# Group norm, top-2 expert MLP, then three multi-scale convolution layers

A Trainium2 kernel in raw Bass, and a series of changes to it. Each change is traced through the code, then its result is given.

`experts_part` normalises the tokens over groups, routes each to two of eight experts and runs the expert products in blocks of 128 rows. Rows and pad rows lie in the DRAM buffer `slots_x`, and weighted results are added into `acc` by indirect DMA. `conv_part` loads `acc` into `tokens` and runs three layers over two pairs of batches, stage `s = 2 * l + pair`. In each stage the tensor engine transposes eight 128-column chunks of `norm`, convolves and mixes two heads per chunk and transposes the results back, and the vector engine adds them into `tokens`. Within each part, the order between engines and DMAs comes from hand-written semaphore counts, such as `pads_in`, `taps_in`, `norm_step`, `back_done` and `summed`.

## The inputs

The reference program's inputs, by name, type and shape:

~~~text
x: float32 [4, 512, 16, 32]
L0_conv_gate_w: float32 [8, 512]
L0_conv_w1: float32 [8, 1024, 512]
L0_conv_w2: float32 [8, 512, 1024]
L0_conv_w3: float32 [8, 1024, 512]
L1_conv_w3: float32 [512, 1, 3]
L1_conv_w7: float32 [512, 1, 7]
L1_conv_w15: float32 [512, 1, 15]
L1_conv_w_mix: float32 [32, 96]
L2_conv_w3: float32 [512, 1, 3]
L2_conv_w7: float32 [512, 1, 7]
L2_conv_w15: float32 [512, 1, 15]
L2_conv_w_mix: float32 [32, 96]
L3_conv_w3: float32 [512, 1, 3]
L3_conv_w7: float32 [512, 1, 7]
L3_conv_w15: float32 [512, 1, 15]
L3_conv_w_mix: float32 [32, 96]
~~~

## The kernel

This version passes the check below. Parts that the changes do not touch are left out, as marked.

~~~python
import concourse.bass as bass
from concourse import mybir
from contextlib import ExitStack
P = 128
BATCH, SEQ, D, F, E = 4, 512, 512, 1024, 8
QUARTERS = SEQ // P
TILES = BATCH * QUARTERS
TOKENS = BATCH * SEQ
TOP_K = 2
KD = D // P
KF = F // P
GROUP = SEQ // 32
GROUP_LANES = GROUP // QUARTERS
EPS = 1e-5
MAX_BLOCKS = (TOP_K * TOKENS + E * (P - 1)) // P
STRIDE = 2
META = 4
ROW = D + META
LOW = -3.0e38
FREE = 1
LAYERS, HEADS, HD = 3, 16, 32
SCALES = (3, 7, 15)
HEAD_IN = len(SCALES) * HD
PHASES = QUARTERS
PAIR = 2
PT = PAIR * QUARTERS
LEAD = 4
CHUNK_STARTS = [0, 128, 256, 64, 192, 448, 384, 320]
CHUNKS = len(CHUNK_STARTS)
LATE_RUNS = [(128, 160), (288, 320), (448, 512)]
XW = D + 64
def head_place(h):
    start = HEAD_IN * h % D
    begin = start // P * P if start % P <= P - HEAD_IN else (start - 64) // P * P + 64
    return CHUNK_STARTS.index(begin), start - begin
def head_taps(h):
    return SCALES[min((HEAD_IN * h + HEAD_IN - 1) // D, 2)]
CHUNK_HEADS = [[h for h in range(HEADS) if head_place(h)[0] == c] for c in range(CHUNKS)]
ORDER = [h for hs in CHUNK_HEADS for h in hs]
MIX_AT, _at = {}, 0
for _h in range(HEADS):
    MIX_AT[_h] = _at
    _at += (head_taps(_h) + 2 * (PHASES - 1)) * HD
MIX_COLS = _at
TAPS = max(SCALES)
MIX_MAX = TAPS * HD
EARLY = 6
def build(nc, x, gate_wT, w13T, w2T, taps, mixT, out):
    f32, f32r, i32, u32 = mybir.dt.float32, mybir.dt.float32r, mybir.dt.int32, mybir.dt.uint32
    ALU, ACT, AX = mybir.AluOpType, mybir.ActivationFunctionType, mybir.AxisListType
    slots_x = nc.dram_tensor("slots_x", [(MAX_BLOCKS + 1 + E) * P, ROW], f32).ap()
    acc = nc.dram_tensor("acc", [TOKENS + P, D], f32).ap()
    with ExitStack() as ctx:
        def sb(name, shape):
            return ctx.enter_context(nc.sbuf_tensor(name, shape, f32))
        ident = sb("ident", [P, P])
        group_mean = sb("group_mean", [P, P])
        taps_sb = sb("taps_sb", [P, LAYERS + 1, HEADS, TAPS])
        mix_sb = sb("mix_sb", [P, LAYERS + 1, 2, HD])
        taps_in = ctx.enter_context(nc.semaphore("taps_in"))
        experts_part(nc, x, gate_wT, w13T, w2T, slots_x, acc, ident, group_mean, taps, mixT, taps_sb, mix_sb, taps_in)
        conv_part(nc, acc, out, ident, group_mean, taps_sb, mix_sb, taps_in)
def wait_apart(eng, semaphore, value, counter):
    eng.wait_ge(semaphore, value)
    eng.sem_inc(counter, 1)
def experts_part(nc, x, gate_wT, w13T, w2T, slots_x, acc, ident, group_mean, taps, mixT, taps_sb, mix_sb, taps_in):
    f32, f32r, i32, u32 = mybir.dt.float32, mybir.dt.float32r, mybir.dt.int32, mybir.dt.uint32
    ALU, ACT, AX = mybir.AluOpType, mybir.ActivationFunctionType, mybir.AxisListType
    x_rows = x.rearrange("b (p q) h w -> b p q (h w)", q=QUARTERS)
    with ExitStack() as ctx:
        def sb(name, shape, dt=f32):
            return ctx.enter_context(nc.sbuf_tensor(name, shape, dt))
        def ps(name, shape):
            return ctx.enter_context(nc.psum_tensor(name, shape, f32))
        def sem(name):
            return ctx.enter_context(nc.semaphore(name))
# ... lines 77 to 179 left out
        passed = sem("passed")
        block = ctx.enter_context(nc.Block(name="experts"))
        def load_w13(eng, e, k):
            eng.dma_start(w13_raw[:, k], w13T[bass.ds(e, 1), k].rearrange("o p t n -> (o p) t n"))\
               .then_inc(w13_in[k], 16)
        def load_w2(eng, e, half):
            k = slice(half * KF // 2, (half + 1) * KF // 2)
            eng.dma_start(w2_raw[:, k], w2T[bass.ds(e, 1), :, k].rearrange("o p t n -> (o p) t n"))\
               .then_inc(w2_in[half], 16)
        def last_block_of(eng, e):
            return eng.value_load(table[0:1, bass.ds(e, 1)], min_val=0, max_val=MAX_BLOCKS - 1)
        def all_blocks(eng, new_expert, body, after_first):
            def one_expert(e, first, last):
                if not isinstance(e, int):
                    new_expert(e, first)
                body(e, first, True)
                after_first(e, first)
                with eng.If(last > first):
                    with eng.Fori(first + 1, last + 1) as g:
                        body(e, g, False)
            one_expert(0, 0, last_block_of(eng, 0))
            with eng.Fori(1, E) as e:
                one_expert(e, last_block_of(eng, e - 1) + 1, last_block_of(eng, e))
        @block.sync
        def _(sp):
            for b in range(BATCH):
                sp.dma_start(rows[:, b * QUARTERS:(b + 1) * QUARTERS, 0:D], x_rows[b]).then_inc(x_in[b], 16)
            for k in range(KD):
                load_w13(sp, 0, k)
            for half in range(2):
                sp.wait_ge(xT_done, half + 1)
                load_w2(sp, 0, half)
            sp.wait_ge(row_in, 16)
            sp.wait_ge(pads_in, 16 * (E + 1))
            sp.dma_start(taps_sb[:, 0:LAYERS], taps).then_inc(taps_in, 16)
            sp.dma_start(mix_sb[:, 0:LAYERS], mixT).then_inc(taps_in, 16)
            with sp.Fori(1, E) as e:
                for k in range(KD):
                    sp.wait_ge(w13_ok, (e - 1) * KD + k + 1)
                    load_w13(sp, e, k)
                for half in range(2):
                    sp.wait_ge(w2_ok, (e - 1) * 2 + half + 1)
                    load_w2(sp, e, half)
        @block.gpsimd
        def _(pool):
            steps = [0]
            def step(ins):
                steps[0] += 1
                ins.then_inc(pool_step, 1)
                pool.wait_ge(pool_step, steps[0])
            step(nc.gpsimd.memset(ident[:, :], 0.0))
            step(nc.gpsimd.affine_select(out=ident[:, :], in_=ident[:, :], compare_op=ALU.not_equal, fill=1.0,
                                         base=0, pattern=[[-1, P]], channel_multiplier=1))
            step(nc.gpsimd.memset(group_mean[:, :], 1.0 / GROUP_LANES))
            blocks = group_mean[:, :].rearrange("p (a c) -> p a c", c=GROUP_LANES)
            step(nc.gpsimd.affine_select(out=blocks, in_=blocks, compare_op=ALU.is_ge, fill=0.0, base=0,
                                         pattern=[[-GROUP_LANES, P // GROUP_LANES], [0, GROUP_LANES]],
                                         channel_multiplier=1))
            step(nc.gpsimd.affine_select(out=blocks, in_=blocks, compare_op=ALU.is_ge, fill=0.0,
                                         base=GROUP_LANES - 1,
                                         pattern=[[GROUP_LANES, P // GROUP_LANES], [0, GROUP_LANES]],
                                         channel_multiplier=-1))
            nc.gpsimd.memset(ones, 1.0).then_inc(consts, 1)
            step(nc.gpsimd.memset(before, 1.0))
            step(nc.gpsimd.affine_select(out=before, in_=before, compare_op=ALU.is_ge, fill=0.0,
                                         base=-1, pattern=[[1, P]], channel_multiplier=-1))
            step(nc.gpsimd.memset(pad_row, 0.0))
            step(nc.gpsimd.memset(pad_row[:, D + 1:D + 2], -1.0))
            step(nc.gpsimd.iota(pad_id[:, :], pattern=[[0, 1]], base=TOKENS, channel_multiplier=1))
            step(nc.gpsimd.tensor_copy(pad_row[:, D:D + 1].bitcast(i32), pad_id[:, :]))
            step(nc.gpsimd.iota(ids[:, :].rearrange("p (b q) -> p b q", q=QUARTERS),
                                pattern=[[SEQ, BATCH], [1, QUARTERS]], base=0, channel_multiplier=QUARTERS))
            step(nc.gpsimd.iota(rev[:, :], pattern=[[-1, E]], base=E, channel_multiplier=0,
                                allow_small_or_imprecise_dtypes=True))
            step(nc.gpsimd.iota(thresholds[:, :], pattern=[[P, TILES - 1]], base=P, channel_multiplier=0,
                                allow_small_or_imprecise_dtypes=True))
# ... lines 256 to 262 left out
            nc.gpsimd.memset(restart[:, :, 0:1], 0.0).then_inc(consts, 1)
            pool.wait_ge(w13_in[KD - 1], 16)
            pool.dma_start(acc[0:TOKENS, :].rearrange("(p a) n -> p (a n)", p=P),
                           x.rearrange("b (p a) h w -> (b p) (a h w)", a=TOKENS // P)).then_inc(acc_ready, 16)
# ... lines 267 to 273 left out
            def pad(e):
                pool.indirect_dma_start(
                    out=slots_x[:, :], out_offset=bass.IndirectOffsetOnAxis(pad_slot_id[:, e:e + 1].bitcast(u32), 0),
                    in_=pad_row, in_offset=None).then_inc(pads_in, 16)
            pool.wait_ge(pad_slots_ready, 1)
            for e in range(3):
                pad(e)
            pool.wait_ge(scattered, 16 * TOP_K * TILES)
            pool.wait_ge(pads_in, 16 * 3)
            pool.dma_start(block_row[:, :], slots_x[2 * P:3 * P, 0:D]).then_inc(row_in, 16)
            for e in range(3, E + 1):
                pad(e)
            pool.wait_ge(pads_in, 16 * (E + 1))
            pool.wait_ge(acc_ready, 32)
            def add_block(g):
                wait_apart(pool, y_ok, g + 1 + FREE, passed)
                pool.indirect_dma_start(
                    out=acc[:, :], out_offset=bass.IndirectOffsetOnAxis(meta[:, 0:1].bitcast(u32), 0),
                    in_=y_row[:, 0:D], in_offset=None, compute_op=ALU.add).then_inc(added, 16)
                wait_apart(pool, added, 16 * (g + 1), passed)
            def weigh_block(g):
                pool.dma_start(meta[:, :], slots_x[bass.ds(g * P, P), D:ROW]).then_inc(meta_in, 16)
                wait_apart(pool, meta_in, 16 * (g + 1), passed)
                nc.gpsimd.tensor_scalar(weight[:, :], meta[:, 1:2], my_slot[:, :], meta[:, 3:4],
                                        ALU.is_equal, ALU.mult).then_inc(w_step, 1)
                wait_apart(pool, w_step, 2 * g + 1, passed)
                nc.gpsimd.tensor_scalar(my_slot[:, :], my_slot[:, :], float(P), None, ALU.add).then_inc(w_step, 1)
                nc.gpsimd.tensor_tensor(weight[:, :], weight[:, :], meta[:, 2:3], ALU.add).then_inc(weight_ok, 1)
                wait_apart(pool, w_step, 2 * g + 2, passed)
                wait_apart(pool, weight_ok, g + 1, passed)
            def body(e, g, first):
                if isinstance(g, int):
                    return
                with pool.If(g > 1):
                    pool.wait_ge(xT_done, g + 1)
                    pool.dma_start(block_row[:, :], slots_x[bass.ds((g + 1) * P, P), 0:D]).then_inc(row_in, 16)
                    add_block(g - 2)
                weigh_block(g - 1)
# ... lines 312 to 318 left out
        def _(act):
            act.sem_inc(y_ok, FREE)
            act.dma_start(gate_sb[:, :, :], gate_wT).then_inc(gate_in, 16)
            def root(b):
                act.wait_ge(rooted, 2 * b + 1)
                nc.scalar.activation(rstd[:, b, 1:2], rstd[:, b, 0:1], ACT.Sqrt).then_inc(rooted, 1)
            def copy_gate_xT(b):
                if b >= 2:
                    act.wait_ge(gate_done, b - 1)
                for k in range(KD):
                    act.wait_ge(gxT_ps, KD * b + k + 1)
                    nc.scalar.activation(gate_xT[:, b % 2, k, :], gate_banks[k], ACT.Copy).then_inc(gxT_sb, 1)
            def copy_logits_T(b):
                act.wait_ge(gate_done, b + 1)
                if b >= 2:
                    act.wait_ge(logits, b - 1)
                nc.scalar.activation(logits_T[:, b % 2, :], xT_ps[0:E, :], ACT.Copy).then_inc(logits_T_ok, 1)
# ... lines 336 to 343 left out
            def split_w13(e, g0):
                for k in range(KD):
                    act.wait_ge(w13_in[k], 16 * (e + 1))
                    if not isinstance(e, int):
                        act.wait_ge(up_done, g0 * KD + (k + 1 - KD))
                    nc.scalar.activation(w13_hi[:, k], w13_raw[:, k], ACT.Copy).then_inc(w13_hi_ok, 1)
            def split_w2(e, g0):
                if not isinstance(e, int):
                    act.wait_ge(down_done, g0 + FREE)
                for half in range(2):
                    act.wait_ge(w2_in[half], 16 * (e + 1))
                    k = slice(half * KF // 2, (half + 1) * KF // 2)
                    nc.scalar.activation(w2_hi[:, k], w2_raw[:, k], ACT.Copy).then_inc(w2_hi_ok, 1)
            def xT_high(g):
                act.wait_ge(xT_done, g + 1)
                nc.scalar.activation(xT_hi[:, :, :].rearrange("p a n -> p (a n)"), xT_ps[:, :], ACT.Copy).then_inc(xT_hi_ok, 1)
            def hT_high(g):
                act.wait_ge(hT_done, g + 1)
                act.wait_ge(down_done, g + FREE)
                nc.scalar.activation(hT_hi[:, :, :], hT_ps[:, :, :], ACT.Copy).then_inc(hT_hi_ok, 1)
            def weigh_y(g):
                act.wait_ge(down_done, g + 1 + FREE)
                act.wait_ge(weight_ok, g + 1)
                nc.scalar.activation(y_row[:, 0:D], y_ps[:, :], ACT.Copy, scale=weight[:, :]).then_inc(y_ok, 1)
            def body(e, g, first):
                if not isinstance(g, int):
                    with act.If(g > 1):
                        weigh_y(g - 2)
                    hT_high(g - 1)
                act.wait_ge(up_done, KD * (g + 1))
                if not isinstance(g, int):
                    act.wait_ge(hidden_ok, g)
                nc.scalar.activation(silu[:, :].rearrange("p (a n) -> p a n", a=2), gate_ps[:, :, :], ACT.Silu).then_inc(silu_ok, 1)
                xT_high(g + 1)
# ... lines 378 to 386 left out
        def _(dve):
            steps = [0]
            def step(ins):
                steps[0] += 1
                ins.then_inc(d_step, 1)
                dve.wait_ge(d_step, steps[0])
            def flush():
                dve.wait_ge(d_step, steps[0])
            def count(ins):
                steps[0] += 1
                ins.then_inc(d_step, 1)
            def lane_statistics(b):
                dve.wait_ge(x_in[b], 16)
                for q in range(QUARTERS):
                    count(nc.vector.bn_stats(bn[:, b, q, :], rows[:, b * QUARTERS + q, 0:D]))
                flush()
                nc.vector.bn_aggr(mv[:, b, :], bn[:, b, :, :].rearrange("p q s -> p (q s)")).then_inc(averaged, 1)
            def deviation(b):
                dve.wait_ge(stat_ps, 2 * b + 1)
                step(nc.vector.tensor_copy(gmv[:, b, :], up_ps[:, 0, 2 * b:2 * b + 2]))
                step(nc.vector.tensor_scalar(dev[:, b, 0:1], mv[:, b, 0:1], gmv[:, b, 0:1], None, ALU.subtract))
                nc.vector.tensor_tensor(dev[:, b, 1:2], dev[:, b, 0:1], dev[:, b, 0:1], ALU.mult).then_inc(centred, 1)
            def variance(b):
                dve.wait_ge(stat_ps, 2 * b + 2)
                nc.vector.tensor_scalar(rstd[:, b, 0:1], up_ps[:, 1, b:b + 1], gmv[:, b, 1:2], EPS, ALU.add, ALU.add).then_inc(rooted, 1)
            def normalise(b):
                dve.wait_ge(rooted, 2 * b + 2)
                step(nc.vector.reciprocal(rstd[:, b, 2:3], rstd[:, b, 1:2]))
                r = rows[:, b * QUARTERS:(b + 1) * QUARTERS, 0:D]
                nc.vector.tensor_scalar(r, r, gmv[:, b, 0:1], rstd[:, b, 2:3], ALU.subtract, ALU.mult).then_inc(normed, 1)
# ... lines 417 to 426 left out
            dve.wait_ge(consts, 2)
            dve.wait_ge(logits, BATCH)
            step(nc.vector.tensor_copy(lg[:, :, :].rearrange("p i e -> p (i e)"), y_ps[:, 0:TILES * E]))
            def pick(source, top, which, onehot):
                step(nc.vector.tensor_reduce(best[:, top, :], source, axis=AX.X, op=ALU.max))
                step(nc.vector.tensor_tensor(eq[:, :, :], source, best[:, top, :, None].to_broadcast(bc), ALU.is_equal))
                step(nc.vector.tensor_tensor(score[:, :, :], eq[:, :, :], rev[:, None, :].to_broadcast(bc), ALU.mult))
                step(nc.vector.tensor_reduce(best[:, which, :], score[:, :, :], axis=AX.X, op=ALU.max))
                step(nc.vector.tensor_tensor(onehot, score[:, :, :], best[:, which, :, None].to_broadcast(bc), ALU.is_equal))
# ... lines 436 to 478 left out
            def find_places(g, slots):
                nc.vector.tensor_tensor(place[:, g], slot_row[:, None, :].to_broadcast([P, TILES, P]),
                                        slots[:, :, None].to_broadcast([P, TILES, P]), ALU.is_equal).then_inc(place_ok, 1)
            step(nc.vector.tensor_tensor(best[:, 4, :], best[:, 6, :], best[:, 7, :], ALU.min))
            find_places(0, best[:, 4, :])
            def block_1_and_pads():
# ... lines 485 to 497 left out
                nc.vector.tensor_copy(pad_slot_id[:, :], pad_slot[:, 0, :]).then_inc(pad_slots_ready, 1)
            def split_w13(e, g0, chunks=range(KD)):
                for k in chunks:
                    dve.wait_ge(w13_hi_ok, KD * e + (k + 1))
                    nc.vector.tensor_tensor(w13_lo[:, k], w13_raw[:, k], w13_hi[:, k].bitcast(f32),
                                            ALU.subtract).then_inc(w13_ok, 1)
            def split_w2(e, g0):
                for half in range(2):
                    dve.wait_ge(w2_hi_ok, 2 * e + (half + 1))
                    k = slice(half * KF // 2, (half + 1) * KF // 2)
                    nc.vector.tensor_tensor(w2_lo[:, k], w2_raw[:, k], w2_hi[:, k].bitcast(f32),
                                            ALU.subtract).then_inc(w2_ok, 1)
            def xT_low(g):
                dve.wait_ge(xT_hi_ok, g + 1)
                nc.vector.tensor_tensor(xT_lo[:, :, :].rearrange("p a n -> p (a n)"), xT_ps[:, :],
                                        xT_hi[:, :, :].rearrange("p a n -> p (a n)").bitcast(f32), ALU.subtract).then_inc(xT_ok, 1)
            def hT_low(g):
                dve.wait_ge(hT_hi_ok, g + 1)
                nc.vector.tensor_tensor(hT_lo[:, :, :], hT_ps[:, :, :], hT_hi[:, :, :].bitcast(f32),
                                        ALU.subtract).then_inc(hT_ok, 1)
# ... lines 518 to 534 left out
        def _(pe):
            pe.sem_inc(down_done, FREE)
            pe.wait_ge(pool_step, 5)
            def group_means(b):
                pe.wait_ge(averaged, b + 1)
                nc.tensor.matmul(up_ps[:, 0, 2 * b:2 * b + 2], group_mean[:, :], mv[:, b, :], start=True, stop=True).then_inc(stat_ps, 1)
            def group_deviation(b):
                pe.wait_ge(centred, b + 1)
                nc.tensor.matmul(up_ps[:, 1, b:b + 1], group_mean[:, :], dev[:, b, 1:2], start=True, stop=True).then_inc(stat_ps, 1)
            def transpose_batch(b):
                pe.wait_ge(normed, b + 1)
                for k in range(KD):
                    if b:
                        pe.wait_ge(gxT_sb, KD * (b - 1) + k + 1)
                    for q in range(QUARTERS):
                        last = nc.tensor.transpose(gate_banks[k][:, q * P:(q + 1) * P],
                                                   rows[:, b * QUARTERS + q, k * P:(k + 1) * P], ident[:, :])
                    last.then_inc(gxT_ps, 1)
            def gate_product(b):
                if b:
                    pe.wait_ge(logits_T_ok, b)
                for k in range(KD):
                    pe.wait_ge(gxT_sb, KD * b + k + 1)
                    last = nc.tensor.matmul(xT_ps[0:E, :], gate_sb[:, k, :], gate_xT[:, b % 2, k, :],
                                            start=(k == 0), stop=(k == KD - 1))
                last.then_inc(gate_done, 1)
            def transpose_logits(b):
                pe.wait_ge(logits_T_ok, b + 1)
                for q in range(QUARTERS):
                    i = b * QUARTERS + q
                    last = nc.tensor.transpose(y_ps[:, i * E:(i + 1) * E], logits_T[:, b % 2, q * P:(q + 1) * P], ident[0:E, 0:E])
                last.then_inc(logits, 1)
            group_means(0)
            group_deviation(0)
# ... lines 569 to 587 left out
            end_0, first_1, end_1 = (
                pe.value_load(table[0:1, E + n:E + n + 1], min_val=0, max_val=TILES // STRIDE) for n in range(3))
            def gather(g, begin, end):
                pe.wait_ge(place_ok, g + 1)
                if g:
                    pe.wait_ge(xT_ok, g)
                def nothing(start):
                    return nc.tensor.matmul(xT_ps[:, :], rows[0:1, 0, 0:P], pad_row[0:1, 0:KD * P], start=start, stop=not start)
                def group_of_tiles(n):
                    for i in range(n * STRIDE, (n + 1) * STRIDE):
                        for k in range(KD):
                            nc.tensor.matmul(xT_ps[:, k * P:(k + 1) * P], rows[:, i, k * P:(k + 1) * P], place[:, g, i, :],
                                             start=False, stop=False)
# ... lines 601 to 609 left out
            def next_rows(g):
                pe.wait_ge(row_in, 16 * g)
                for k in range(KD):
                    last = nc.tensor.transpose(xT_ps[:, k * P:(k + 1) * P], block_row[:, k * P:(k + 1) * P], ident[:, :])
                last.then_inc(xT_done, 1)
            def down(g, w2_count):
                pe.wait_ge(y_ok, g + FREE)
                pe.wait_ge(w2_ok, w2_count)
                pe.wait_ge(hT_hi_ok, g + 1)
# ... lines 619 to 622 left out
                for k in range(KF):
                    last = nc.tensor.matmul(y_ps[:, :], hT_lo[:, k, :], w2_hi[:, k, :], start=False, stop=(k == KF - 1))
                last.then_inc(down_done, 1)
            def body(e, g, first):
                pe.wait_ge(xT_ok, g + 1)
                for k in range(KD):
                    pe.wait_ge(w13_ok, KD * e + (k + 1))
                    for a, b in ((xT_hi, w13_hi), (xT_hi, w13_lo), (xT_lo, w13_hi)):
                        for t, o in ((0, gate_ps), (1, up_ps)):
                            for n in range(2):
                                last = nc.tensor.matmul(o[:, n, :], a[:, k, :], b[:, k, t, n * 512:(n + 1) * 512],
                                                        start=(k == 0 and a is xT_hi and b is w13_hi),
                                                        stop=(k == KD - 1 and a is xT_lo))
                    last.then_inc(up_done, 1)
                if isinstance(g, int):
                    gather(1, first_1, end_1)
# ... lines 639 to 643 left out
                for k in range(KF):
                    last = nc.tensor.transpose(hT_ps[:, k, :], hidden[:, k * P:(k + 1) * P], ident[:, :])
                last.then_inc(hT_done, 1)
            pe.wait_ge(table_ready, 1)
            gather(0, None, end_0)
            all_blocks(pe, lambda e, g: None, body, lambda e, g: None)
            down(last_block_of(pe, E - 1), 2 * E)
def conv_part(nc, acc, out, ident, group_mean, taps_sb, mix_sb, taps_in):
    f32, f32r = mybir.dt.float32, mybir.dt.float32r
    ALU, ACT = mybir.AluOpType, mybir.ActivationFunctionType
    acc_rows = acc[0:TOKENS, :].rearrange("(b p q) n -> b p q n", p=P, q=QUARTERS)
    out_rows = out.rearrange("b (p q) h w -> b p q (h w)", q=QUARTERS)
    STATS, CENTRED, ROOTED, FIRST_CHUNK, NORM_STEPS = 10, 13, 14, 17, 21
    with ExitStack() as ctx:
        def sb(name, shape, dt=f32):
            return ctx.enter_context(nc.sbuf_tensor(name, shape, dt))
        def ps(name, shape):
            return ctx.enter_context(nc.psum_tensor(name, shape, f32))
        def sem(name):
            return ctx.enter_context(nc.semaphore(name))
        tokens = sb("tokens", [P, TILES, D])
        norm = sb("norm", [P, PT, XW])
        ch_hi = [sb(f"ch_hi{i}", [P, PAIR, QUARTERS, LEAD + P], f32r) for i in range(2)]
        ch_lo = [sb(f"ch_lo{i}", [P, PAIR, QUARTERS, LEAD + P], f32r) for i in range(2)]
        mix_hi = sb("mix_hi", [P, MIX_COLS], f32r)
        mix_lo = sb("mix_lo", [P, MIX_COLS], f32r)
        product = [sb(f"product{i}", [P, MIX_MAX]) for i in range(4)]
        mixed = sb("mixed", [P, 2, PAIR * P])
        bn = sb("bn_c", [P, PAIR, QUARTERS, 6])
        mv = sb("mv_c", [P, PAIR, 2])
        gmv = sb("gmv_c", [P, PAIR, 2])
        dev = sb("dev_c", [P, PAIR])
        dev2 = sb("dev2_c", [P, PAIR])
        var = sb("var_c", [P, PAIR])
        std = sb("std_c", [P, PAIR])
        rstd = sb("rstd_c", [P, PAIR])
        chT_ps = ps("chT_ps", [P, PT, P])
        mixed_ps = [ps(f"mixed_ps{i}", [P, 512]) for i in range(2)]
        back_ps = ps("back_ps", [P, 2, PAIR, P])
        stat_ps = ps("stat_ps", [P, 512])
        stat2_ps = ps("stat2_ps", [P, 512])
        half_in = [sem(f"half_in{i}") for i in range(2 * PAIR)]
        rest_in = sem("rest_in")
        zeroed = sem("zeroed")
        norm_step = sem("norm_step")
        stat_done = sem("stat_done")
        root_ok = sem("root_ok")
        chT_done = sem("chT_done")
        ch_hi_ok = sem("ch_hi_ok")
        ch_ok = sem("ch_ok")
        head_done = sem("head_done")
        mixed_ok = sem("mixed_ok")
        back_done = sem("back_done")
        summed = sem("summed")
        product_ok = sem("product_ok")
        mix_hi_ok = sem("mix_hi_ok")
        mix_ok = sem("mix_ok")
        stored = sem("stored")
        passed = sem("passed_c")
        block = ctx.enter_context(nc.Block(name="convolutions"))
        def middle(t, h):
            at = MIX_AT[h] + (PHASES - 1) * HD
            return t[:, at:at + head_taps(h) * HD]
        @block.sync
        def _(sp):
            for n in range(2 * PAIR):
                b, q = n // 2, n % 2 * 2
                sp.dma_start(tokens[:, 2 * n:2 * n + 2, :], acc_rows[b, :, q:q + 2]).then_inc(half_in[n], 16)
            for b in range(PAIR, BATCH):
                sp.dma_start(tokens[:, b * QUARTERS:(b + 1) * QUARTERS, :], acc_rows[b]).then_inc(rest_in, 16)
            last = CHUNKS * (2 * LAYERS - 1) + FREE
            sp.wait_ge(summed, last)
            for b in range(PAIR):
                sp.dma_start(out_rows[b], tokens[:, b * QUARTERS:(b + 1) * QUARTERS, :]).then_inc(stored, 16)
            early_runs = [(begin, end) for begin, end in zip([0] + [r[1] for r in LATE_RUNS], [r[0] for r in LATE_RUNS])]
            for chunks, runs in ((CHUNKS - 2, early_runs), (CHUNKS, LATE_RUNS)):
                sp.wait_ge(summed, last + chunks)
                for b in range(PAIR, BATCH):
                    for begin, end in runs:
                        sp.dma_start(out_rows[b, :, :, begin:end],
                                     tokens[:, b * QUARTERS:(b + 1) * QUARTERS, begin:end]).then_inc(stored, 16)
            sp.wait_ge(stored, 16 * (PAIR + PAIR * 2 * len(LATE_RUNS)))
        @block.gpsimd
        def _(pool):
            for i in range(2):
                nc.gpsimd.memset(ch_hi[i][:, :, :, 0:LEAD].bitcast(f32), 0.0).then_inc(zeroed, 1)
                nc.gpsimd.memset(ch_lo[i][:, :, :, 0:LEAD].bitcast(f32), 0.0).then_inc(zeroed, 1)
            for h in ORDER:
                for t in (mix_hi, mix_lo):
                    k = head_taps(h)
                    for at in (MIX_AT[h], MIX_AT[h] + (PHASES - 1 + k) * HD):
                        nc.gpsimd.memset(t[:, at:at + (PHASES - 1) * HD].bitcast(f32), 0.0).then_inc(zeroed, 1)
        def layers(eng, stage):
            with eng.Fori(0, LAYERS) as l:
                for pair in range(2):
                    stage(l, pair)
        @block.scalar
        def _(act):
            def root(s):
                act.wait_ge(norm_step, NORM_STEPS * s + ROOTED)
                nc.scalar.activation(std[:, :], var[:, :], ACT.Sqrt).then_inc(root_ok, 1)
            def high(s, c):
                act.wait_ge(chT_done, CHUNKS * s + (c + 1))
                nc.scalar.activation(ch_hi[c % 2][:, :, :, LEAD:].rearrange("p b q n -> p (b q) n"),
                                     chT_ps[:, :, :], ACT.Copy).then_inc(ch_hi_ok, 1)
            def mix_high(l, o):
                h = ORDER[o]
                act.wait_ge(product_ok, HEADS * l + (o + 1))
                nc.scalar.activation(middle(mix_hi, h), product[o % 4][:, 0:head_taps(h) * HD], ACT.Copy).then_inc(mix_hi_ok, 1)
            def evacuate(s, o):
                act.wait_ge(head_done, HEADS * s + (o + 1) + FREE)
                act.wait_ge(back_done, CHUNKS * s + o // 2 + FREE)
                nc.scalar.activation(mixed[:, o % 2, :], mixed_ps[o % 2][:, 0:PAIR * P], ACT.Copy).then_inc(mixed_ok, 1)
            def stage(l, pair):
                s = 2 * l + pair
                for c in range(CHUNKS):
                    if c < CHUNKS - 1:
                        act.wait_ge(head_done, HEADS * s + 2 * c + FREE)
                        high(s, c + 1)
                    if c == 6:
                        root(s + 1)
                    evacuate(s, 2 * c)
                    if c == CHUNKS - 1:
                        high(s + 1, 0)
                    evacuate(s, 2 * c + 1)
                    if pair == 1 and c >= 1:
                        with act.If(l < LAYERS - 1):
                            mix_high(l + 1, 2 * c - 2)
                            mix_high(l + 1, 2 * c - 1)
                if pair == 1:
                    with act.If(l < LAYERS - 1):
                        mix_high(l + 1, HEADS - 2)
                        mix_high(l + 1, HEADS - 1)
            act.sem_inc(mixed_ok, 2)
            for o in range(EARLY):
                mix_high(0, o)
            root(0)
            high(0, 0)
            for o in range(EARLY, HEADS):
                mix_high(0, o)
            layers(act, stage)
        @block.vector
        def _(dve):
            def stats(s, pair, b):
                for q in range(QUARTERS):
                    if s is None and q % 2 == 0:
                        dve.wait_ge(half_in[2 * b + q // 2], 16)
                    nc.vector.bn_stats(bn[:, b, q, :], tokens[:, pair * PT + b * QUARTERS + q, :]).then_inc(norm_step, 1)
            def aggregate(s):
                wait_apart(dve, norm_step, NORM_STEPS * s + 8, passed)
                for b in range(PAIR):
                    nc.vector.bn_aggr(mv[:, b, :], bn[:, b, :, :].rearrange("p q s -> p (q s)")).then_inc(norm_step, 1)
            def deviate(s):
                dve.wait_ge(stat_done, 2 * s + 1)
                nc.vector.tensor_copy(gmv[:, :, :].rearrange("p b s -> p (b s)"), stat_ps[:, 0:4]).then_inc(norm_step, 1)
                dve.wait_ge(norm_step, NORM_STEPS * s + 11)
                nc.vector.tensor_tensor(dev[:, :], mv[:, :, 0], gmv[:, :, 0], ALU.subtract).then_inc(norm_step, 1)
                dve.wait_ge(norm_step, NORM_STEPS * s + 12)
                nc.vector.tensor_tensor(dev2[:, :], dev[:, :], dev[:, :], ALU.mult).then_inc(norm_step, 1)
            def variance(s):
                dve.wait_ge(stat_done, 2 * s + 2)
                nc.vector.scalar_tensor_tensor(var[:, :], stat2_ps[:, 0:2], EPS, gmv[:, :, 1], ALU.add, ALU.add).then_inc(norm_step, 1)
            def normalise(s, pair):
                dve.wait_ge(root_ok, s + 1)
                nc.vector.reciprocal(rstd[:, :], std[:, :]).then_inc(norm_step, 1)
                dve.wait_ge(norm_step, NORM_STEPS * s + 15)
                dve.wait_ge(chT_done, CHUNKS * s)
                for at, n in ((0, P), (P, D - P), (D, XW - D)):
                    for b in range(PAIR):
# ... lines 813 to 817 left out
            def low(s, c):
                dve.wait_ge(ch_hi_ok, CHUNKS * s + (c + 1))
                nc.vector.tensor_tensor(ch_lo[c % 2][:, :, :, LEAD:].rearrange("p b q n -> p (b q) n"), chT_ps[:, :, :],
                                        ch_hi[c % 2][:, :, :, LEAD:].rearrange("p b q n -> p (b q) n").bitcast(f32),
                                        ALU.subtract).then_inc(ch_ok, 1)
            def add_back(s, pair, c):
                dve.wait_ge(back_done, CHUNKS * s + (c + 1) + FREE)
                for j, h in enumerate(CHUNK_HEADS[c]):
                    t = tokens[:, pair * PT:(pair + 1) * PT, h * HD:(h + 1) * HD]
                    ins = nc.vector.tensor_tensor(t, t, back_ps[:, j, :, :].rearrange("p b (q d) -> p (b q) d", d=HD), ALU.add)
                ins.then_inc(summed, 1)
            def mix_product(l, o):
                h = ORDER[o]
# ... lines 831 to 842 left out
            def mix_low(l, o):
                h = ORDER[o]
                dve.wait_ge(mix_hi_ok, HEADS * l + (o + 1))
                nc.vector.tensor_tensor(middle(mix_lo, h), product[o % 4][:, 0:head_taps(h) * HD],
                                        middle(mix_hi, h).bitcast(f32), ALU.subtract).then_inc(mix_ok, 1)
            def stage(l, pair):
                s = 2 * l + pair
                for c in range(CHUNKS):
# ... lines 851 to 862 left out
                    if c < 2:
                        dve.wait_ge(summed, CHUNKS * s + FREE)
                        stats(s + 1, 1 - pair, c)
                    if c == 2:
# ... lines 867 to 869 left out
                    if pair == 1 and c >= 1:
                        with dve.If(l < LAYERS - 1):
                            mix_product(l + 1, 2 * c - 2)
                            mix_product(l + 1, 2 * c - 1)
                            if c >= 2:
                                mix_low(l + 1, 2 * c - 4)
                                mix_low(l + 1, 2 * c - 3)
                if pair == 1:
                    add_back(s, pair, CHUNKS - 1)
                    with dve.If(l < LAYERS - 1):
                        mix_product(l + 1, HEADS - 2)
                        mix_product(l + 1, HEADS - 1)
                        for o in range(HEADS - 4, HEADS):
                            mix_low(l + 1, o)
            dve.sem_inc(summed, FREE)
            dve.wait_ge(taps_in, 32)
            for o in range(EARLY):
                mix_product(0, o)
                if o >= 3:
                    mix_low(0, o - 3)
            for b in range(PAIR):
                stats(None, 0, b)
            aggregate(0)
            mix_low(0, EARLY - 3)
            deviate(0)
            mix_low(0, EARLY - 2)
            variance(0)
            mix_low(0, EARLY - 1)
            normalise(0, 0)
            low(0, 0)
            for o in range(EARLY, HEADS):
                mix_product(0, o)
                if o >= EARLY + 2:
                    mix_low(0, o - 2)
            mix_low(0, HEADS - 2)
            mix_low(0, HEADS - 1)
            dve.wait_ge(rest_in, 16 * PAIR)
            layers(dve, stage)
        @block.tensor
        def _(pe):
            def mean_over_groups(s, second):
                pe.wait_ge(norm_step, NORM_STEPS * s + (CENTRED if second else STATS))
                if second:
                    ins = nc.tensor.matmul(stat2_ps[:, 0:PAIR], group_mean[:, :], dev2[:, :], start=True, stop=True)
                else:
                    ins = nc.tensor.matmul(stat_ps[:, 0:2 * PAIR], group_mean[:, :], mv[:, :, :].rearrange("p b s -> p (b s)"), start=True, stop=True)
                ins.then_inc(stat_done, 1)
            def transpose_chunk(c):
                at = CHUNK_STARTS[c]
                for i in range(PT):
                    last = nc.tensor.transpose(chT_ps[:, i, :], norm[:, i, at:at + P], ident[:, :])
                last.then_inc(chT_done, 1)
            def head(l, s, o):
                h = ORDER[o]
                k, c = head_taps(h), o // 2
                pe.wait_ge(mix_ok, HEADS * l + (o + 1))
                pe.wait_ge(mixed_ok, HEADS * s + (o + 1))
                res = mixed_ps[o % 2][:, 0:PAIR * P].rearrange("p (b n) -> p b n", b=PAIR)
                shifts = range(-(k - 1), PHASES)
                for r in shifts:
                    a, q = r // PHASES, r % PHASES
                    at = MIX_AT[h] + (PHASES - 1 - r) * HD
                    for w, x in ((mix_hi, ch_hi), (mix_hi, ch_lo), (mix_lo, ch_hi)):
                        last = nc.tensor.matmul(res, w[:, at:at + P], x[c % 2][:, :, q, LEAD + a:LEAD + a + P],
                                                start=(r == shifts[0] and w is mix_hi and x is ch_hi),
                                                stop=(r == shifts[-1] and w is mix_lo))
                last.then_inc(head_done, 1)
            def back(s, c):
                pe.wait_ge(summed, CHUNKS * s + c + FREE)
                pe.wait_ge(mixed_ok, HEADS * s + (2 * c + 4))
                for j in range(2):
                    for b in range(PAIR):
                        last = nc.tensor.transpose(back_ps[:, j, b, :], mixed[:, j, b * P:(b + 1) * P], ident[:, :])
                last.then_inc(back_done, 1)
            def stage(l, pair):
                s = 2 * l + pair
                for c in range(CHUNKS):
                    pe.wait_ge(ch_ok, CHUNKS * s + (c + 1))
                    if c == 0:
                        pe.wait_ge(norm_step, NORM_STEPS * (s + 1))
                    if c < CHUNKS - 1:
                        transpose_chunk(c + 1)
                    head(l, s, 2 * c)
                    if c:
                        back(s, c - 1)
                    elif pair:
                        back(s - 1, CHUNKS - 1)
                    if c == 3:
                        mean_over_groups(s + 1, False)
                    if c == 5:
                        mean_over_groups(s + 1, True)
                    if c == CHUNKS - 1:
                        pe.wait_ge(norm_step, NORM_STEPS * (s + 1) + FIRST_CHUNK)
                        transpose_chunk(0)
                    head(l, s, 2 * c + 1)
                if pair:
                    back(s, CHUNKS - 1)
            pe.sem_inc(head_done, FREE)
# ... lines 968 to 974 left out
_OUT = (BATCH, SEQ, 16, 32)
def kernel(**inputs):
# ... lines 977 to 998 left out
    args = [nc.dram_tensor(k, v.shape, mybir.dt.from_np(v.dtype), kind="ExternalInput").ap() for k, v in arrays.items()]
    out = nc.dram_tensor("out", _OUT, mybir.dt.float32, kind="ExternalOutput").ap()
# ... lines 1001 to 1003 left out
~~~

## The check

Each version is built for the chip and then run in the instruction-level simulator with its race detector on. The run must end, and the outputs must be finite and agree with the reference within bounds. A version can fail by a data race (a PSUM bank conflict among them), a semaphore race, a deadlock, NaN or inf, wrong values, a read of memory that it has not written, or a refusal by the build. The simulator fills memory that was never written with NaN and refuses most reads of bytes that still belong to an earlier tile.

## Change 1, to the kernel above

~~~diff
--- before.py
+++ after.py
@@ -210,7 +210,6 @@
                 sp.wait_ge(xT_done, half + 1)
                 load_w2(sp, 0, half)
             sp.wait_ge(row_in, 16)
-            sp.wait_ge(pads_in, 16 * (E + 1))
             sp.dma_start(taps_sb[:, 0:LAYERS], taps).then_inc(taps_in, 16)
             sp.dma_start(mix_sb[:, 0:LAYERS], mixT).then_inc(taps_in, 16)
             with sp.Fori(1, E) as e:
~~~

The sync engine no longer waits for `pads_in` to reach `16 * (E + 1)` before it issues the loads of `taps_sb` and `mix_sb`. Two things are to be checked: whether every read of `slots_x` that needs the pad rows is ordered after them by a wait elsewhere, and whether the loads into `taps_sb` and `mix_sb` need no ordering that the `pads_in` wait supplied.

Each `pad(e)` adds 16 to `pads_in`, and `E + 1` = 9 of them make 144. The Pool engine issues them, and its DMAs read `slots_x` back. The load of `slots_x[2 * P:3 * P, 0:D]` follows `pool.wait_ge(pads_in, 16 * 3)`, when only three pads have been issued. `weigh_block` and the `block_row` loads in `body` come after Pool's own `pool.wait_ge(pads_in, 16 * (E + 1))`. The Trainium skill's page "DMA: Bandwidth & Descriptors" says that the full count means the data has landed. The sync block of the experts reads `x_rows`, `w13T`, `w2T`, `taps` and `mixT`, so its wait guarded no read of `slots_x`.

`taps_sb` and `mix_sb` are entered in the `ExitStack` of `build`, outside both parts, so they keep their own bytes throughout. Their loads read kernel inputs and add 16 each to `taps_in`. In `conv_part`, `dve.wait_ge(taps_in, 32)` stands before the first `mix_product`, and 2 x 16 = 32 needs both loads complete. Neither load depends on a pad row.

Verdict: it passes the check.

Result: the version passed the check.

## Change 2, on top of change 1

~~~diff
--- before.py
+++ after.py
@@ -25,14 +25,13 @@
 PAIR = 2
 PT = PAIR * QUARTERS
 LEAD = 4
-CHUNK_STARTS = [0, 128, 256, 64, 192, 448, 384, 320]
-CHUNKS = len(CHUNK_STARTS)
-LATE_RUNS = [(128, 160), (288, 320), (448, 512)]
+CHUNKS = 8
 XW = D + 64
 def head_place(h):
     start = HEAD_IN * h % D
-    begin = start // P * P if start % P <= P - HEAD_IN else (start - 64) // P * P + 64
-    return CHUNK_STARTS.index(begin), start - begin
+    if start % P <= P - HEAD_IN:
+        return start // P, start % P
+    return D // P + (start - 64) // P, (start - 64) % P
 def head_taps(h):
     return SCALES[min((HEAD_IN * h + HEAD_IN - 1) // D, 2)]
 CHUNK_HEADS = [[h for h in range(HEADS) if head_place(h)[0] == c] for c in range(CHUNKS)]
@@ -710,18 +709,11 @@
                 sp.dma_start(tokens[:, 2 * n:2 * n + 2, :], acc_rows[b, :, q:q + 2]).then_inc(half_in[n], 16)
             for b in range(PAIR, BATCH):
                 sp.dma_start(tokens[:, b * QUARTERS:(b + 1) * QUARTERS, :], acc_rows[b]).then_inc(rest_in, 16)
-            last = CHUNKS * (2 * LAYERS - 1) + FREE
-            sp.wait_ge(summed, last)
-            for b in range(PAIR):
-                sp.dma_start(out_rows[b], tokens[:, b * QUARTERS:(b + 1) * QUARTERS, :]).then_inc(stored, 16)
-            early_runs = [(begin, end) for begin, end in zip([0] + [r[1] for r in LATE_RUNS], [r[0] for r in LATE_RUNS])]
-            for chunks, runs in ((CHUNKS - 2, early_runs), (CHUNKS, LATE_RUNS)):
-                sp.wait_ge(summed, last + chunks)
-                for b in range(PAIR, BATCH):
-                    for begin, end in runs:
-                        sp.dma_start(out_rows[b, :, :, begin:end],
-                                     tokens[:, b * QUARTERS:(b + 1) * QUARTERS, begin:end]).then_inc(stored, 16)
-            sp.wait_ge(stored, 16 * (PAIR + PAIR * 2 * len(LATE_RUNS)))
+            for pair in range(2):
+                sp.wait_ge(summed, CHUNKS * (2 * (LAYERS - 1) + pair + 1) + FREE)
+                for b in range(pair * PAIR, (pair + 1) * PAIR):
+                    sp.dma_start(out_rows[b], tokens[:, b * QUARTERS:(b + 1) * QUARTERS, :]).then_inc(stored, 16)
+            sp.wait_ge(stored, 16 * BATCH)
         @block.gpsimd
         def _(pool):
             for i in range(2):
@@ -914,7 +906,7 @@
                     ins = nc.tensor.matmul(stat_ps[:, 0:2 * PAIR], group_mean[:, :], mv[:, :, :].rearrange("p b s -> p (b s)"), start=True, stop=True)
                 ins.then_inc(stat_done, 1)
             def transpose_chunk(c):
-                at = CHUNK_STARTS[c]
+                at = c * P if c < D // P else (c - D // P) * P + 64
                 for i in range(PT):
                     last = nc.tensor.transpose(chT_ps[:, i, :], norm[:, i, at:at + P], ident[:, :])
                 last.then_inc(chT_done, 1)
~~~

The chunk table is replaced by a computed numbering, aligned chunks before offset ones, and each output batch is stored whole once its pair is finished. Two things are to be checked: whether `head_place` and `transpose_chunk` give every chunk the same columns of `norm`, and whether each `summed` threshold covers every `add_back` into the `tokens` being stored, with `stored` awaited in full.

For chunks 0 to 7 `transpose_chunk` starts at 0, 128, 256, 384, 64, 192, 320, 448. `head_place` returns `start // P` when `start % P` is at most 32, which is start `c * P`, and otherwise `D // P + (start - 64) // P`, which is the offset start. Head 9 has `start` 352, so chunk 6 and offset 32, and 320 + 32 = 352. Head 15 has 416, so chunk 3 and offset 32, and 384 + 32 = 416. Every chunk receives two heads, as `o // 2` in `head` needs. Chunk 0 still reads columns 0:128, and chunk 7 ends at 576, which is `XW`. Both sides agree.

`summed` starts at `FREE` = 1 and gains one per `add_back`, eight per stage. Pair 0 is stored at 8 * 5 + 1 = 41, after stages 0 to 4. Stage 5 adds only to `tokens` of pair 1. Pair 1 is stored at 49, after all 48 adds. Four stores add 64 to `stored`, and `16 * BATCH` is 64.

Verdict: it passes the check.

Result: the version passed the check.

## Change 3, to the kernel above

~~~diff
--- before.py
+++ after.py
@@ -31,8 +31,9 @@
 XW = D + 64
 def head_place(h):
     start = HEAD_IN * h % D
-    begin = start // P * P if start % P <= P - HEAD_IN else (start - 64) // P * P + 64
-    return CHUNK_STARTS.index(begin), start - begin
+    if start % P <= P - HEAD_IN:
+        return start // P, start % P
+    return D // P + (start - 64) // P, (start - 64) % P
 def head_taps(h):
     return SCALES[min((HEAD_IN * h + HEAD_IN - 1) // D, 2)]
 CHUNK_HEADS = [[h for h in range(HEADS) if head_place(h)[0] == c] for c in range(CHUNKS)]
@@ -915,7 +916,7 @@
                     ins = nc.tensor.matmul(stat_ps[:, 0:2 * PAIR], group_mean[:, :], mv[:, :, :].rearrange("p b s -> p (b s)"), start=True, stop=True)
                 ins.then_inc(stat_done, 1)
             def transpose_chunk(c):
-                at = CHUNK_STARTS[c]
+                at = c * P if c < D // P else (c - D // P) * P + 64
                 for i in range(PT):
                     last = nc.tensor.transpose(chT_ps[:, i, :], norm[:, i, at:at + P], ident[:, :])
                 last.then_inc(chT_done, 1)
~~~

`head_place` and `transpose_chunk` now compute chunk numbers and start columns by formula, while `CHUNK_STARTS` and `LATE_RUNS` keep their values. Two things are to be checked: whether `transpose_chunk(c)` reads the columns that `head_place` assumes for the heads of chunk `c`, and whether `LATE_RUNS` covers all `tokens` columns that `add_back` writes for the last two chunks.

`head_place` gives an aligned head chunk `start // P` and any other `D // P + (start - 64) // P`; `transpose_chunk` starts these at `c * P` and `(c - D // P) * P + 64`. Head 5 has `start` 480, so chunk 7 and offset 32, and 448 + 32 = 480. The columns of `norm` agree.

Chunk 6 now holds heads 9 and 14, and chunk 7 holds heads 5 and 10. `add_back` writes columns `h * HD` onward: 288:320 and 448:480, then 160:192 and 320:352. `LATE_RUNS` covers 128:160, 288:320 and 448:512, so the early runs are 0:128, 160:288 and 320:448, and both heads of chunk 7 lie in early runs.

The sync engine passes `last + chunks` = 41 + 6 = 47 after chunks 0 to 5 of stage 5 and issues the store of 160:288 for batch 2. `add_back` for chunk 7 waits only for `back_done`, and `back` only for `summed` and `mixed_ok`; `stored` is awaited only by the sync engine at its end. Head 5, the first of the two, overwrites `tokens` columns 160:192 while that DMA may still be reading them.

Verdict: it fails with a data race.

Result: the version failed with a data race.

~~~text
RaceCondition: Single-core race (core 0)
WRITE(tokens) without proper synchronization with prior op READ(tokens) that updates stored to 64, but this WRITE only waited on stored >= 0. The prior op is SDMA packets on HWDGE queue of SP (qSPDynamicHW) engines 0,1,2,3,4,5,6,7,8,9,10,11,12,13,14,15 (#63 on engine 0).
Prior Instruction I-2145 :  SP DMACopy out=[dt.float32@out_set+524448:[[512, 512], [1, 1], [1, 128]]] in=[dt.float32@tokens_set+4256:[[8192, 128], [512, 4], [1, 128]]] queue=qSPDynamicHW mode=Copy oob_is_err=True cce_op=AluOpType.bypass single_packet=False ant_dge_precooked=False  update:S[stored]+=16
[cut]
~~~

## Change 4, on top of change 2

~~~diff
--- before.py
+++ after.py
@@ -209,14 +209,18 @@
                 sp.wait_ge(xT_done, half + 1)
                 load_w2(sp, 0, half)
             sp.wait_ge(row_in, 16)
+            sp.wait_ge(pads_in, 16 * (E + 1))
             sp.dma_start(taps_sb[:, 0:LAYERS], taps).then_inc(taps_in, 16)
             sp.dma_start(mix_sb[:, 0:LAYERS], mixT).then_inc(taps_in, 16)
             with sp.Fori(1, E) as e:
                 for k in range(KD):
                     sp.wait_ge(w13_ok, (e - 1) * KD + k + 1)
+                    if k >= 2:
+                        sp.wait_ge(w13_in[k - 2], 16 * (e + 1))
                     load_w13(sp, e, k)
                 for half in range(2):
                     sp.wait_ge(w2_ok, (e - 1) * 2 + half + 1)
+                    sp.wait_ge(w13_in[KD - 2 + half], 16 * (e + 1))
                     load_w2(sp, e, half)
         @block.gpsimd
         def _(pool):
~~~

The sync engine again waits for all pads before loading `taps_sb`, and its expert loop waits on `w13_in` of a load two places earlier before issuing each weight load from a trip's third on. Two things are to be checked: whether each added `w13_in` wait names a count reached by loads already issued, and whether `pads_in` reaches `16 * (E + 1)` without needing anything the sync engine issues later.

There is one semaphore `w13_in[k]` per `k`, and each `load_w13` adds 16 to it: 16 from expert 0, then 16 per trip, so `16 * (e + 1)` once the load of trip `e` lands. At `k` = 2 and 3 the waits name `w13_in[0]` and `w13_in[1]`, whose loads were issued two places earlier in the same trip. The two `w2` loads wait on `w13_in[2]` and `w13_in[3]`, issued in the `k` loop just finished. A DMA already issued waits for no engine, so all four counts arrive.

`pads_in` must reach 16 * 9 = 144. The line before, `sp.wait_ge(row_in, 16)`, also stands in the version it starts from, and `row_in` is raised by Pool's load of `slots_x[2 * P:3 * P, 0:D]`. Pool has by then passed `pad_slots_ready`, `scattered` and `pads_in` at 48. Directly after that load it issues `pad(e)` for `e` = 3 to 8 with no wait between. Six more pads bring 48 to 144 with nothing further from the sync engine.

Verdict: it passes the check.

Result: the version passed the check.

## Change 5, on top of change 1

~~~diff
--- before.py
+++ after.py
@@ -914,7 +914,7 @@
                     ins = nc.tensor.matmul(stat_ps[:, 0:2 * PAIR], group_mean[:, :], mv[:, :, :].rearrange("p b s -> p (b s)"), start=True, stop=True)
                 ins.then_inc(stat_done, 1)
             def transpose_chunk(c):
-                at = CHUNK_STARTS[c]
+                at = c * P if c < D // P else (c - D // P) * P + 64
                 for i in range(PT):
                     last = nc.tensor.transpose(chT_ps[:, i, :], norm[:, i, at:at + P], ident[:, :])
                 last.then_inc(chT_done, 1)
~~~

`transpose_chunk` now computes its start column from the chunk number instead of reading `CHUNK_STARTS`; `head_place` is unchanged. Two things are to be checked: whether the columns of `norm` that `transpose_chunk(0)` reads are written by the time `norm_step` reaches the `FIRST_CHUNK` count, and whether the computed start equals, for every chunk, the `begin` from which `head_place` derives its heads' offsets.

In each stage `norm_step` counts 8 for the statistics, 2 for `aggregate`, 3 for `deviate`, 1 for `variance` and 1 for `reciprocal`, so 15. The first piece `(0, P)` of `normalise` covers two batches, steps 16 and 17, and `FIRST_CHUNK` is 17. `transpose_chunk(0)` starts at 0 under the formula and reads columns 0:128, which are written. Chunks 1 to 7 follow `pe.wait_ge(norm_step, NORM_STEPS * (s + 1))`, and the largest start, 448, ends at `XW` = 576.

`head_place` still takes its chunk number from `CHUNK_STARTS`: chunks 3 to 7 begin at 64, 192, 448, 384, 320. The formula starts them at 384, 64, 192, 320, 448. Only chunks 0, 1 and 2 agree. Head 9 has `start` 352, so `begin` is 320, chunk 7, offset 32. `transpose_chunk(7)` starts at 448, so partition 32 holds column 480 of `norm` where column 352 belongs. Ten of the sixteen heads convolve the wrong channels, and `add_back` adds those results into `tokens` in every layer.

Verdict: it gives wrong values.

Result: the version gave wrong values.

~~~text
output 0 (4, 512, 16, 32): relative error 2.714e-01 (under 2e-2 is asked for); farthest at (1, 87, 9, 7): 2.556454658508301 for 0.1915191113948822
~~~
